# A change to a kernel

A Trainium2 kernel in Tile. Each change is traced through the code before it is run; then its result is given, and at the end why.

## The reference

~~~python
import numpy as np
import jax
import jax.numpy as jnp
def _softmax(x, axis=-1):
    return jax.nn.softmax(x, axis=axis)
def _gelu(x):
    return jax.nn.gelu(x, approximate=True)
def _silu(x):
    return jax.nn.silu(x)
def _sigmoid(x):
    return jax.nn.sigmoid(x)
def _layernorm(x, axis=-1, eps=1e-05):
    m = jnp.mean(x, axis=axis, keepdims=True)
    v = jnp.var(x, axis=axis, keepdims=True)
    return (x - m) / jnp.sqrt(v + eps)
def _scatter_add(tgt, idx, src, axis=0):
    return tgt.at[idx].add(src)
def _segment_sum(src, seg, n):
    return jax.ops.segment_sum(src, seg, n)
kernel_name = 'mk_gnn_resnorm_d1_gnn_r8_3df9fb'
def setup_inputs(seed: int=0):
    np.random.seed(seed)
    _w = jnp.asarray
    def _rec_inputs():
        import jax
        import jax.numpy as jnp
        _gk = jax.random.key(seed)
        x = -0.0006008 + 1.001 * jax.random.normal(jax.random.fold_in(_gk, 1), (6250, 128), jnp.float32)
        src = jax.random.randint(jax.random.fold_in(_gk, 2), (100000,), 0, 6250, jnp.int32)
        dst = jax.random.randint(jax.random.fold_in(_gk, 3), (100000,), 0, 6250, jnp.int32)
        _o = jnp.argsort(dst, stable=True)
        src = src[_o]
        dst = dst[_o]
        edge_attr_128 = 0.000167468 + 1.0002 * jax.random.normal(jax.random.fold_in(_gk, 11), (100000, 128), jnp.float32)
        return (x, src, dst, edge_attr_128)
    x, src, dst, edge_attr_128 = _rec_inputs()
    def _L0_gnn_setup():
        import jax, jax.numpy as jnp
        import numpy as np
        N_NODES = 2500
        N_EDGES = 40000
        D = 128
        LN_EPS = 1e-05
        key = jax.random.key(seed)
        k1, k2, k3, k4 = jax.random.split(key, 4)
        x = jax.random.normal(k1, (N_NODES, D), dtype=jnp.float32)
        edge_index = jax.random.randint(k2, (2, N_EDGES), 0, N_NODES, dtype=jnp.int64)
        edge_attr = jax.random.normal(k3, (N_EDGES, D), dtype=jnp.float32)
        W = jax.random.normal(k4, (3 * D, D), dtype=jnp.float32) / np.sqrt(3 * D)
        b = jnp.zeros((D,), dtype=jnp.float32)
        gamma = jnp.ones((D,), dtype=jnp.float32)
        beta = jnp.zeros((D,), dtype=jnp.float32)
        return {'x': x, 'edge_index': edge_index, 'edge_attr': edge_attr, 'W': W, 'b': b, 'gamma': gamma, 'beta': beta}
    _L0_gnn_all = _L0_gnn_setup()
    _L0_gnn_in = {k: v for k, v in _L0_gnn_all.items() if k in ('W', 'b', 'gamma', 'beta')}
    del _L0_gnn_all
    return {'x': x, 'src': src, 'dst': dst, 'edge_attr_128': edge_attr_128, 'L0_gnn_W': _L0_gnn_in['W'], 'L0_gnn_b': _L0_gnn_in['b'], 'L0_gnn_gamma': _L0_gnn_in['gamma'], 'L0_gnn_beta': _L0_gnn_in['beta']}
def reference(x, src, dst, edge_attr_128, L0_gnn_W, L0_gnn_b, L0_gnn_gamma, L0_gnn_beta):
    import jax
    import jax.numpy as jnp
    def _L0_gnn_ref(x, edge_index, edge_attr, W, b, gamma, beta):
        import jax, jax.numpy as jnp
        import numpy as np
        N_NODES = 2500
        N_EDGES = 40000
        D = 128
        LN_EPS = 1e-05
        row, col = (edge_index[0], edge_index[1])
        msg_in = jnp.concatenate([x[row], x[col], edge_attr], axis=-1)
        h = msg_in @ W + b
        mu = jnp.mean(h, axis=-1, keepdims=True)
        var = jnp.mean(jnp.square(h - mu), axis=-1, keepdims=True)
        h = (h - mu) * jax.lax.rsqrt(var + LN_EPS) * gamma + beta
        msg = jax.nn.relu(h)
        out = jax.ops.segment_sum(msg, row, num_segments=x.shape[0])
        return out
    edge_index = jnp.stack([src, dst])
    x = _layernorm(x + _L0_gnn_ref(x, edge_index, edge_attr_128, L0_gnn_W, L0_gnn_b, L0_gnn_gamma, L0_gnn_beta), axis=-1)
    return x
_drawn_inputs = setup_inputs
def setup_inputs(seed=0):
    import zlib
    import numpy as np
    out = dict(_drawn_inputs(seed))
    spreads = {'L0_gnn_b': (0.0, 0.1), 'L0_gnn_gamma': (1.0, 0.2), 'L0_gnn_beta': (0.0, 0.1)}
    factors = {}
    for name, (base, spread) in spreads.items():
        noise = np.random.default_rng([zlib.crc32(name.encode()), seed]).standard_normal(out[name].shape)
        drawn = base * np.exp(spread * noise) if base else spread * noise
        out[name] = jnp.asarray(drawn.astype(out[name].dtype))
    for name, factor in factors.items():
        out[name] = (out[name] * factor).astype(out[name].dtype)
    return out
~~~

## The kernel

This version passes the check below. Parts that the changes do not touch are left out, as marked.

~~~python
from contextlib import ExitStack
import concourse.bass as bass
import concourse.tile as tile
from concourse import mybir
from concourse._compat import with_exitstack
from concourse.masks import make_identity
F32 = mybir.dt.float32
BF16 = mybir.dt.bfloat16
I32 = mybir.dt.int32
AF = mybir.ActivationFunctionType
ALU = mybir.AluOpType
AX = mybir.AxisListType
P = 128
D = 128
LN_EPS = 1e-5
N = 6250
E = 100000
TILES = 782
LAST = E - (TILES - 1) * P
NB, BN = 50, 125
RUN = 8
# ... lines 22 to 37 stand in the diff
BIG = 1.0e4
def first_tiles():
    out = [0]
    for n, _, _, _ in SPLITS:
        out.append(out[-1] + n)
    assert out[-1] == TILES
    return out
def dram_ap(t, offset, ap):
    return bass.AP(tensor=t.tensor, offset=t.offset + offset, ap=ap)
def col_bc(t, n):
    return t.unsqueeze(2).to_broadcast([t.shape[0], t.shape[1], n])
def row_bc(t, n):
    return t.unsqueeze(1).to_broadcast([t.shape[0], n, t.shape[1]])
def flat(t):
    return t.rearrange("p t d -> p (t d)")
def fast_path(ctx, tc, io, bad_d):
    nc = tc.nc
    first_tile = first_tiles()
    const = ctx.enter_context(tc.tile_pool(name="const", bufs=1))
    dram = ctx.enter_context(tc.tile_pool(name="dram", bufs=1, space=bass.MemoryType.DRAM))
    psum = ctx.enter_context(tc.tile_pool(name="psum", bufs=1, space=bass.MemoryType.PSUM))
    xb_d = [dram.tile([3, hi - lo, D], BF16, name=f"xb_d{k}") for k, (lo, hi) in enumerate(TABLES)]
    drel_d = dram.tile([PIECES, PT * P], BF16, name="drel_d")
    sorted_d = [dram.tile([NB * k * P + n * P, ROW], F32, name=f"sorted{s}")
                for s, (n, k, _, _) in enumerate(SPLITS)]
    tabs = ctx.enter_context(tc.tile_pool(name="tabs", bufs=1))
    place_pool = ctx.enter_context(tc.tile_pool(name="place", bufs=1))
    edge = ctx.enter_context(tc.tile_pool(name="edge", bufs=2))
    early = ExitStack()
    setup = early.enter_context(tc.tile_pool(name="setup", bufs=1))
# ... lines 68 to 93 stand in the diff
    nc.gpsimd.iota(iota_i, pattern=[[1, P]], base=0, channel_multiplier=0)
    part_i = const.tile([P, 1], I32, name="part_i")
    nc.gpsimd.iota(part_i, pattern=[[1, 1]], base=0, channel_multiplier=1)
    ident = const.tile([P, P], F32, name="ident")
    make_identity(nc, ident)
    spare_i = setup.tile([P, TMAX], I32, name="spare_i")
    nc.gpsimd.iota(spare_i, pattern=[[P, TMAX]], base=0, channel_multiplier=1)
    eps = const.tile([P, 1], F32, name="eps")
    nc.vector.memset(eps, LN_EPS)
# ... lines 103 to 128 stand in the diff
    def clear(s, p0, n, queue):
        _, k, f, _ = SPLITS[s]
        parts = 2 * (k * P - f) // RUN
        return queue.dma_start(
            dram_ap(sorted_d[s], 2 * (p0 * k * P + f) * ROW,
                    [[RUN * ROW, parts], [2 * k * P * ROW, n], [1, RUN * ROW]]),
            row_bc(flat(empty[:parts, :, :]), n))
    sgn = const.tile([P, D], F32, name="sgn")
# ... lines 137 to 140 left out
    def signs():
        nc.vector.tensor_scalar(sgn, gamma_bc, 0.0, 2.0, op0=ALU.is_ge, op1=ALU.mult)
        nc.vector.tensor_scalar(sgn, sgn, -1.0, None, op0=ALU.add)
    def weights(j0, j1):
        nc.vector.tensor_reduce(wsum[:, j0:j1], w3[:, j0:j1, :], axis=AX.X, op=ALU.add)
        nc.vector.tensor_scalar(wmean[:, j0:j1], wsum[:, j0:j1], 1.0 / D, None, op0=ALU.mult)
        for j in range(j0, j1):
            nc.vector.scalar_tensor_tensor(w[:, j, :], w3[:, j, :], wmean[:, j:j + 1], sgn,
                                           op0=ALU.subtract, op1=ALU.mult)
    def biases():
        nc.vector.tensor_reduce(wsum[:, 3:4], b_bc.unsqueeze(1), axis=AX.X, op=ALU.add)
        nc.vector.tensor_scalar(wmean[:, 3:4], wsum[:, 3:4], 1.0 / D, None, op0=ALU.mult)
        nc.vector.scalar_tensor_tensor(bias, b_bc, wmean[:, 3:4], sgn, op0=ALU.subtract,
                                       op1=ALU.mult)
    bkt = const.tile([P, TILES], F32, name="bkt")
    bkt_h = const.tile([P, TILES], BF16, name="bkt_h")
    sloc = const.tile([P, TILES], F32, name="sloc")
    src_f = setup.tile([P, TILES], F32, name="src_f")
    def source_blocks(t0, t1):
        c = slice(t0, t1)
        nc.vector.tensor_copy(src_f[:, c], src_i[:, c])
        nc.vector.tensor_scalar(sloc[:, c], src_f[:, c], 0.5, 1.0 / NB, op0=ALU.add, op1=ALU.mult)
        nc.vector.tensor_scalar(sloc[:, c], sloc[:, c], -0.5, MAGIC, op0=ALU.add, op1=ALU.add)
        nc.vector.tensor_scalar(sloc[:, c], sloc[:, c], -MAGIC, None, op0=ALU.add)
        nc.vector.scalar_tensor_tensor(bkt[:, c], sloc[:, c], -float(NB), src_f[:, c],
                                       op0=ALU.mult, op1=ALU.add)
        nc.vector.tensor_copy(bkt_h[:, c], bkt[:, c])
        nc.vector.tensor_scalar(src_f[:, c], bkt[:, c], 0.5, -0.25, op0=ALU.mult, op1=ALU.add)
        nc.vector.tensor_scalar(src_f[:, c], src_f[:, c], MAGIC, None, op0=ALU.add)
        nc.vector.tensor_scalar(src_f[:, c], src_f[:, c], -MAGIC, None, op0=ALU.add)
        for s, (_, k, _, _) in enumerate(SPLITS):
            u0, u1 = max(t0, first_tile[s]), min(t1, first_tile[s + 1])
            if u0 < u1:
                nc.vector.scalar_tensor_tensor(bkt[:, u0:u1], src_f[:, u0:u1],
                                               2.0 * k * P - 2.0, bkt[:, u0:u1],
                                               op0=ALU.mult, op1=ALU.add)
# ... lines 177 to 192 stand in the diff
        nc.vector.tensor_reduce(ends[:, :, 1], dst_f, axis=AX.X, op=ALU.max)
        for h in range(2):
            nc.vector.tensor_scalar(ends[:, h, :], ends[:, h, :], dst_f[:, h, 0:1], None,
                                    op0=ALU.subtract)
        nc.vector.tensor_scalar(ends[:, :, 0], ends[:, :, 0], 0.0, None, op0=ALU.is_lt)
        nc.vector.tensor_scalar(ends[:, :, 1], ends[:, :, 1], WN - 0.5, None, op0=ALU.is_gt)
        for h in range(2):
            nc.vector.tensor_tensor(bad[:HALF, h:h + 1], ends[:, h, 0:1], ends[:, h, 1:2],
                                    op=ALU.add)
# ... lines 202 to 208 stand in the diff
            nc.vector.tensor_scalar(base_t[:, q0:q1], base_f[:, q0:q1], float(lo), float(hi - WN),
                                    op0=ALU.max, op1=ALU.min)
            nc.vector.tensor_scalar(base_c[:, q0:q1], base_t[:, q0:q1], -float(lo), None,
                                    op0=ALU.add)
    def check_bases():
        nc.vector.tensor_tensor(base_t, base_t, base_f, op=ALU.not_equal)
        nc.vector.tensor_reduce(bad[0:1, 3:4], base_t.unsqueeze(1), axis=AX.X, op=ALU.add)
# ... lines 216 to 248 stand in the diff
                if lo <= n0 < hi:
# ... lines 250 to 255 stand in the diff
        nc.vector.memset(r, -1.0)
    def places(s, t0, T):
        cap = SPLITS[s][1] * P
        oh = place_pool.tile([P, NB, TMAX], BF16, name="oh")
        sc = place_pool.tile([P, NB, TMAX], BF16, name="sc")
        far = place_pool.tile([P, NB, TMAX], F32, name="far")
        oh_v, sc_v, far_v = [
# ... lines 263 to 278 stand in the diff
        yield
        nc.vector.tensor_tensor(at, room[s], ps[:, 0:NB], op=ALU.add)
# ... lines 281 to 286 stand in the diff
        for k, (wt, v) in enumerate(((ident_h, sc_v), (ident, far_v))):
            for b in range(0, NB, PG):
                g = min(PG, NB - b)
                nc.tensor.matmul(sums[:, :g * T], wt, flat(v[:, b:b + g, :]),
                                 start=(k == 0 and b == 0), stop=(k == 1 and b + PG >= NB),
                                 skip_group_check=True)
        yield
        pos_t = place_pool.tile([P, TMAX], F32, name="pos")
        pos = pos_t[:, :T]
        nc.vector.tensor_reduce(pos, sums[:, :PG * T].rearrange("p (g t) -> p t g", g=PG),
                                axis=AX.X, op=ALU.add)
        place = place_pool.tile([P, TMAX], F32, name="place")
        nc.vector.scalar_tensor_tensor(place[:, :T], pos, 2.0, bkt[:, t0:t0 + T],
                                       op0=ALU.mult, op1=ALU.add)
        over = place_pool.tile([P, TMAX], F32, name="over")
        nc.vector.tensor_scalar(over[:, :T], pos, cap - 0.5, None, op0=ALU.is_gt)
        other = place_pool.tile([P, TMAX], F32, name="other")
        nc.vector.scalar_tensor_tensor(other[:, :T], spare[:, :T],
                                       float(NB * cap + (t0 - first_tile[s]) * P),
                                       place[:, :T], op0=ALU.add, op1=ALU.subtract)
# ... lines 307 to 312 stand in the diff
            n = place_pool.tile([P, NB], F32, name="n_edges")
            nc.vector.tensor_scalar(n, r, 1.0, None, op0=ALU.add)
            lo = place_pool.tile([P, NB], F32, name="lo")
            nc.vector.tensor_scalar(lo, n, float(f), None, op0=ALU.is_lt)
            nc.vector.scalar_tensor_tensor(lo, n, float(k * P), lo, op0=ALU.is_gt, op1=ALU.add)
            red = place_pool.tile([P, 1], F32, name="red")
            nc.vector.tensor_reduce(red, lo.unsqueeze(1), axis=AX.X, op=ALU.max)
            nc.vector.tensor_tensor(bad[:, 2:3], bad[:, 2:3], red, op=ALU.add)
    HS, DG = 8, 3
    hs_all = [const.tile([P, PT, ROW], F32, name=f"hs{i}") for i in range(HS)]
# ... lines 323 to 344 stand in the diff
        win = edge.tile([P, D], BF16, name="win", bufs=6)
        i = nc.sync.dma_start(win[:3 * WN, :], xb_d[k][:, bass.ds(base, WN), :])
        held["win", q] = win
        return i
    def edge_hot(q):
        if q >= PIECES:
            return
        m = min(PT, TILES - q * PT)
        c0 = q % DG * PT * P
        oh = edge.tile([P, PT * P], BF16, name="ohd", bufs=3)
        nc.vector.tensor_scalar(oh[:, :m * P], held[q // DG][1][:, c0:c0 + m * P], part_w, None,
                                op0=ALU.is_equal)
        held["oh", q] = oh
    def edges(s, q):
        t0 = q * PT
        m = min(PT, TILES - t0)
        c0 = q % DG * PT * P
        eT = held[q // DG][0][:, c0:c0 + m * P]
        oh, win = held.pop(("oh", q)), held.pop(("win", q))
        hs = hs_all[q % HS]
        hp = psum.tile([P, PT, P], F32, name="hp", bufs=2)
        for j in range(m):
            at = slice(j * P, (j + 1) * P)
            nc.tensor.matmul(hp[:, j, :], eT[:, at], w[:, 2, :], start=True, stop=False)
            nc.tensor.matmul(hp[:, j, :], oh[:3 * WN, at], win[:3 * WN, :],
                             start=False, stop=True)
        evict = nc.scalar.copy(hs[:, :m, 0:D], hp[:, :m, :])
        evicts[q] = evict
        with tc.issue_after(evict.ins):
            nc.scalar.copy(hs[:, :m, D], sloc[:, t0:t0 + m])
        for j in range(m):
            t = t0 + j
            parts = P if t < TILES - 1 else LAST
            i = nc.gpsimd.indirect_dma_start(
                out=sorted_d[s][:, :],
                out_offset=bass.IndirectOffsetOnAxis(ap=place_i[:parts, t:t + 1], axis=0),
                in_=hs[:parts, j, :], in_offset=None,
# ... lines 382 to 387 stand in the diff
        late["blk"] = ctx.enter_context(tc.tile_pool(name="blk", bufs=2))
        late["fin"] = ctx.enter_context(tc.tile_pool(name="fin", bufs=2))
    KMAX = max(k for _, k, _, _ in SPLITS)
    MS = 3
    msg_all = [const.tile([P, KMAX, ACW], F32, name=f"msg{i}") for i in range(MS)]
    for m_ in msg_all:
        nc.gpsimd.memset(m_[:, :, D:ACW], 1.0)
    cut = const.tile([P, D], F32, name="cut")
    g2 = const.tile([P, D], F32, name="g2")
    beta2 = const.tile([P, D], F32, name="beta2")
    def cuts():
        t = const.tile([P, D], F32, name="tmp_g")
        nc.vector.tensor_tensor(g2, gamma_bc, sgn, op=ALU.mult)
        nc.vector.tensor_scalar(t, g2, 1.0e-30, None, op0=ALU.max)
        nc.vector.reciprocal(t, t)
        nc.vector.tensor_tensor(t, t, beta_bc, op=ALU.mult)
        nc.vector.tensor_scalar(t, t, -1.0, BIG, op0=ALU.mult, op1=ALU.min)
        nc.vector.tensor_scalar(cut, t, -BIG, None, op0=ALU.max)
        nc.vector.tensor_scalar(t, t, BIG, None, op0=ALU.is_lt)
        nc.vector.tensor_tensor(g2, g2, t, op=ALU.mult)
        nc.vector.tensor_tensor(beta2, beta_bc, t, op=ALU.mult)
    class Block:
        made = 0
        def __init__(self, s, b):
            self.s, self.b, self.k = s, b, SPLITS[s][1]
# ... lines 413 to 423 stand in the diff
                            [[2 * k * ROW, P], [1, 2 * k * ROW]]))
                late["pair"] = pair
            pair = late["pair"]
            self.hl = bass.AP(tensor=pair.tensor, offset=pair.offset + self.b % 2 * ROW,
                              ap=[list(pair.ap[0]), [2 * ROW, k], [1, ROW]])
            self.ohe = blk.tile([P, KMAX, P], F32, name="ohe", bufs=3)
            nc.vector.tensor_tensor(self.ohe[:, :k, :],
                                    self.hl[:, :, D:D + 1].to_broadcast([P, k, P]),
# ... lines 432 to 438 stand in the diff
        def middle(self):
# ... lines 440 to 456 stand in the diff
            std = blk.tile([P, KMAX], F32, name="std")
            nc.scalar.activation(std[:, :k], ss[:, :k], AF.Sqrt, bias=eps, scale=1.0 / D)
            rstd = blk.tile([P, KMAX], F32, name="rstd")
            nc.vector.reciprocal(rstd[:, :k], std[:, :k])
            for (j0, m), sel in zip(self.groups(), sels):
                for j in range(m):
                    nc.vector.scalar_tensor_tensor(self.msg[:, j0 + j, 0:D], sel[:, j, :],
                                                   rstd[:, j0 + j:j0 + j + 1], cut,
                                                   op0=ALU.mult, op1=ALU.max)
        def end(self):
            k, b = self.k, self.b
            pa = psum.tile([P, 512], F32, name="pa")
# ... lines 469 to 473 left out
            else:
                nc.vector.tensor_tensor(acc[:, b, :], acc[:, b, :], pa[:, :ACW], op=ALU.add)
    FG = 5
    def finish(b0):
        fin = late["fin"]
        xs = fin.tile([P, FG, D], F32, name="xs")
        nc.sync.dma_start(flat(xs), io["xblk"][:, b0 * D:(b0 + FG) * D])
        y = fin.tile([P, FG, D], F32, name="y")
        nc.vector.tensor_tensor(y, acc[:, b0:b0 + FG, 0:D], row_bc(g2, FG), op=ALU.mult)
        nc.vector.tensor_tensor(y, y, xs, op=ALU.add)
        st = fin.tile([P, FG, 6], F32, name="fst")
        mv = fin.tile([P, FG, 2], F32, name="fmv")
        for j in range(FG):
            nc.vector.scalar_tensor_tensor(y[:, j, :], beta2, acc[:, b0 + j, D:D + 1], y[:, j, :],
                                           op0=ALU.mult, op1=ALU.add)
            nc.vector.bn_stats(st[:, j, :], y[:, j, :])
            nc.vector.bn_aggr(mv[:, j, :], st[:, j, :])
        std = fin.tile([P, FG], F32, name="fstd")
        nc.scalar.activation(std, mv[:, :, 1], AF.Sqrt, bias=eps)
        rstd = fin.tile([P, FG], F32, name="frstd")
        nc.vector.reciprocal(rstd, std)
        for j in range(FG):
            nc.vector.tensor_scalar(y[:, j, :], y[:, j, :], mv[:, j, 0:1], rstd[:, j:j + 1],
# ... lines 497 to 565 stand in the diff
            return
        if queue:
            x = Block(*queue.pop(0))
            x.begin()
            stage.append(x)
        if len(stage) > 1 or not queue:
            n_mid = [x for x in stage if not hasattr(x, "mid")]
            if n_mid and (len(n_mid) > 1 or not queue):
                n_mid[0].middle()
                n_mid[0].mid = True
        done = [x for x in stage if hasattr(x, "mid")]
        if len(done) > 1 or (done and not queue and len(stage) == len(done)):
            done[0].end()
            stage.remove(done[0])
# ... lines 580 to 608 stand in the diff
                q0 = (i - LAG) * NB // (slots - LAG)
                q1 = (i - LAG + 1) * NB // (slots - LAG)
# ... lines 611 to 624 stand in the diff
    n_done = 0
    while queue or stage:
        step()
        last = [x for x in ended if x.s == n_split - 1]
        while len(last) >= (n_done + 1) * FG:
            finish(n_done * FG)
            n_done += 1
    assert n_done * FG == NB
@with_exitstack
def gnn_resnorm_kernel(ctx, tc, io):
    nc = tc.nc
    keep = ctx.enter_context(tc.tile_pool(name="keep", bufs=1))
    bad_t = keep.tile([1, 1], I32, name="bad_t")
    with ExitStack() as inner:
        fast_path(inner, tc, io, bad_t)
    flag = nc.values_load(bad_t[0:1, 0:1], min_val=0, max_val=1 << 20,
                          skip_runtime_bounds_check_because="a sum of small counts")
    with tc.If(flag > 0):
        with ExitStack() as inner:
            general_path(inner, tc, io)
G_CHUNK = 16
G_GROUP = 4
G_NODES = 8
def general_path(ctx, tc, io):
    nc = tc.nc
    src, dst, ea = io["src"], io["dst"], io["ea"]
    n_rows = -(-(N + P) // P) * P
    zrows = n_rows // P
    const = ctx.enter_context(tc.tile_pool(name="g_const", bufs=1))
    dram = ctx.enter_context(tc.tile_pool(name="g_dram", bufs=1, space=bass.MemoryType.DRAM))
    psum = ctx.enter_context(tc.tile_pool(name="g_psum", bufs=2, space=bass.MemoryType.PSUM))
# ... lines 656 to 658 left out
    groups = [(b0, min(G_NODES, NB - b0)) for b0 in range(0, NB, G_NODES)]
    def by_block(t, b0, n):
        return dram_ap(t, b0 * D, [[NB * D, BN], [D, n], [1, D]])
    x_sb = const.tile([P, NB, D], F32, name="g_x_sb")
    nc.sync.dma_start(flat(x_sb), io["xblk"])
    ident = const.tile([P, P], F32, name="g_ident")
    make_identity(nc, ident)
    wn = const.tile([P, 2, D], F32, name="g_wn")
    nc.scalar.dma_start(wn, io["W"][0:2 * D, :].rearrange("(k p) d -> p k d", p=P))
# ... lines 668 to 678 left out
    before = const.tile([P, P], F32, name="g_before")
    nc.vector.tensor_scalar(before, kmm, 0.0, None, op0=ALU.is_ge)
    spare_i = const.tile([P, 1], I32, name="g_spare_i")
    nc.gpsimd.iota(spare_i, pattern=[[1, 1]], base=N, channel_multiplier=1)
    spare = const.tile([P, 1], F32, name="g_spare")
    nc.vector.tensor_copy(spare, spare_i)
    with tc.tile_pool(name="g_node", bufs=2) as node:
# ... lines 686 to 689 left out
        for b0, n in groups:
            xa = node.tile([P, G_NODES, D], F32, name="g_xa")
            xb = node.tile([P, G_NODES, D], F32, name="g_xb")
            for j in range(n):
                pt = psum.tile([P, G_GROUP, D], F32, name="g_pt")
                nc.tensor.transpose(pt[:, 0, :BN], x_sb[:BN, b0 + j, :], ident[:BN, :BN])
                xT = node.tile([P, D], F32, name="g_xT")
# ... lines 697 to 712 left out
    with tc.tile_pool(name="g_load", bufs=2) as load, tc.tile_pool(name="g_work", bufs=2) as work:
        for e0, parts, n in chunks:
# ... lines 715 to 729 left out
            for j0 in range(0, n, G_GROUP):
# ... lines 731 to 748 left out
                first = work.tile([P, G_GROUP], F32, name="g_first")
# ... lines 750 to 760 left out
                eT = work.tile([P, G_GROUP, P], F32, name="g_eT")
# ... lines 762 to 803 left out
    with tc.tile_pool(name="g_fin", bufs=2) as fin:
# ... lines 805 to 827 left out
def kernel(**inputs):
# ... lines 829 to 838 left out
    xT = xp.reshape(P, NB, D).transpose(2, 1, 0).reshape(D, NB * P)
# ... lines 840 to 843 left out
    srcT = np.pad(src, (0, pad)).reshape(TILES, P).T
    eT = np.pad(ea, ((0, pad), (0, 0))).T
    dstC = np.pad(dst, (0, PIECES * PT * P - E), mode="edge").reshape(PIECES, PT * P)
# ... lines 847 to 854 left out
    io = {k[3:]: nc.dram_tensor(k, v.shape, mybir.dt.from_np(v.dtype), kind="ExternalInput").ap()
          for k, v in arrays.items()}
    io["out"] = nc.dram_tensor("out", (P, NB * D), F32, kind="ExternalOutput").ap()
# ... lines 858 to 861 left out
~~~

## The check

Each version is built for the chip and then run in the instruction-level simulator with its race detector on. The run must end, and the outputs must be finite and agree with the reference within bounds. A version can fail by a data race, a semaphore race, a deadlock, NaN or inf, wrong values, a read of memory that it has not written, or a refusal by the build. The simulator fills memory that was never written with NaN and refuses most reads of bytes that still belong to an earlier tile. Tile gives a tile its slot at its first write; tiles of one tag take their slots in the order in which the code first writes them, while other ready work may be reordered; a deadlock over slots is found when the kernel is built.

## Change 1, to the kernel above

~~~diff
--- before.py
+++ after.py
@@ -22,16 +22,16 @@
 NPAD = 6400
 PT = 4
 WN = 42
-TABLES = [(0, 1024), (512, 6656)]
-FIRST_TABLE = 28
+TABLES = [(0, 512), (0, 1536), (1024, 6656)]
 PIECES = 196
+TABLE_FROM = [0, 13, 40, PIECES]
 HALF = PIECES // 2
-SPLITS = [(160, 4, 312, [16, 48, 48, 48]), (160, 4, 312, [54, 54, 52]), (160, 4, 312, [54, 54, 52]),
-          (160, 4, 312, [54, 54, 52]), (142, 4, 272, [48, 48, 46])]
-TMAX = 54
-PG = 9
+SPLITS = [(208, 5, 424, [8, 24, 56, 60, 60]), (208, 5, 424, [52] * 4), (204, 5, 416, [51] * 4),
+          (162, 4, 316, [54] * 3)]
+EARLY = 22
+TMAX = 60
+PG = 8
 XG = 4
-G = 4
 ROW = 132
 ACW = 130
 MAGIC = 12582912.0
@@ -68,26 +68,28 @@
     proj_pool = early.enter_context(tc.tile_pool(name="proj", bufs=2))
     xT_of = {}
     def load_x(g, k):
-        xT = proj_pool.tile([P, XG * P], F32, name="xT", bufs=4)
+        xT = proj_pool.tile([P, XG * P], F32, name="xT", bufs=3)
         n = min(XG * P, (NPAD if k == 0 else TABLES[-1][1]) - g * XG * P)
         nc.sync.dma_start(xT[:, :n], io[("xT", "xN")[k]][:, g * XG * P:g * XG * P + n])
         xT_of[g, k] = xT
     n0 = SPLITS[0][3][0]
-    src_i = setup.tile([P, TILES], I32, name="src_i")
-    nc.sync.dma_start(src_i[:, :n0], io["srcT"][:, :n0])
-    load_x(0, 1)
-    dst_i = setup.tile([HALF, 2, PT * P], I32, name="dst_i")
-    nc.sync.dma_start(dst_i, io["dstC"])
-    load_x(1, 1)
-    nc.sync.dma_start(src_i[:, n0:], io["srcT"][:, n0:])
     b_bc = const.tile([P, D], F32, name="b_bc")
     gamma_bc = const.tile([P, D], F32, name="gamma_bc")
     beta_bc = const.tile([P, D], F32, name="beta_bc")
     w3 = const.tile([P, 3, D], F32, name="w3")
+    w_in = io["W"].rearrange("(k p) d -> p k d", p=P)
+    src_i = setup.tile([P, TILES], I32, name="src_i")
+    dst_i = setup.tile([HALF, 2, PT * P], I32, name="dst_i")
+    base_i = setup.tile([1, PIECES], I32, name="base_i")
+    nc.scalar.dma_start(w3[:, 1, :], w_in[:, 1, :])
+    nc.sync.dma_start(src_i[:, :n0], io["srcT"][:, :n0])
     nc.scalar.dma_start(gamma_bc, dram_ap(io["gamma"], 0, [[0, P], [1, D]]))
-    nc.scalar.dma_start(w3, io["W"].rearrange("(k p) d -> p k d", p=P))
-    base_i = setup.tile([1, PIECES], I32, name="base_i")
+    load_x(0, 1)
+    nc.scalar.dma_start(dst_i, io["dstC"])
+    nc.sync.dma_start(src_i[:, n0:], io["srcT"][:, n0:])
     nc.scalar.dma_start(base_i, io["base"])
+    nc.scalar.dma_start(w3[:, 2, :], w_in[:, 2, :])
+    nc.scalar.dma_start(w3[:, 0, :], w_in[:, 0, :])
     for t, v in ((b_bc, io["b"]), (beta_bc, io["beta"])):
         nc.scalar.dma_start(t, dram_ap(v, 0, [[0, P], [1, D]]))
     iota_i = const.tile([P, P], I32, name="iota_i")
@@ -103,26 +105,28 @@
     ones_h = const.tile([P, P], BF16, name="ones_h")
     nc.vector.memset(ones_h, 1.0)
     iota_row = const.tile([P, P], F32, name="iota_row")
-    nc.vector.tensor_copy(iota_row, iota_i)
     beside = psum.tile([P, 512], F32, name="beside")
     iota_p, zero_p, at = beside[:, 0:P], beside[:, P:P + 1], beside[:, 2 * P:2 * P + NB]
-    nc.vector.tensor_copy(iota_p, iota_i)
-    nc.vector.memset(zero_p, 0.0)
     part = const.tile([P, 1], F32, name="part")
-    nc.vector.tensor_copy(part, part_i)
     before = const.tile([P, P], BF16, name="before")
-    nc.vector.tensor_scalar(before, iota_row, part, None, op0=ALU.is_gt)
     ident_h = const.tile([P, P], BF16, name="ident_h")
-    nc.vector.tensor_copy(ident_h, ident)
     spare = const.tile([P, TMAX], F32, name="spare")
-    nc.vector.tensor_copy(spare, spare_i)
     part_w = const.tile([P, 1], F32, name="part_w")
     over_w = const.tile([P, 2], F32, name="over_w")
-    nc.vector.tensor_scalar(over_w[:, 0:1], part, WN - 0.5, float(WN), op0=ALU.is_gt, op1=ALU.mult)
-    nc.vector.tensor_scalar(over_w[:, 1:2], part, 2 * WN - 0.5, float(WN), op0=ALU.is_gt,
-                            op1=ALU.mult)
-    nc.vector.tensor_tensor(part_w, part, over_w[:, 0:1], op=ALU.subtract)
-    nc.vector.tensor_tensor(part_w, part_w, over_w[:, 1:2], op=ALU.subtract)
+    def constants():
+        nc.vector.tensor_copy(iota_p, iota_i)
+        nc.vector.tensor_copy(iota_row, iota_i)
+        nc.vector.tensor_copy(part, part_i)
+        nc.vector.memset(zero_p, 0.0)
+        nc.vector.tensor_scalar(before, iota_row, part, None, op0=ALU.is_gt)
+        nc.vector.tensor_copy(spare, spare_i)
+        nc.vector.tensor_scalar(over_w[:, 0:1], part, WN - 0.5, float(WN), op0=ALU.is_gt,
+                                op1=ALU.mult)
+        nc.vector.tensor_scalar(over_w[:, 1:2], part, 2 * WN - 0.5, float(WN), op0=ALU.is_gt,
+                                op1=ALU.mult)
+        nc.vector.tensor_tensor(part_w, part, over_w[:, 0:1], op=ALU.subtract)
+        nc.vector.tensor_tensor(part_w, part_w, over_w[:, 1:2], op=ALU.subtract)
+        nc.vector.tensor_copy(ident_h, ident)
     empty = const.tile([P, RUN, ROW], F32, name="empty")
     nc.gpsimd.memset(empty, 0.0)
     nc.gpsimd.memset(empty[:, :, D:D + 1], 200.0)
@@ -177,16 +181,18 @@
         if t1 == TILES:
             for p0 in range(LAST, P, 32):
                 nc.vector.memset(bkt_h[p0:p0 + 32, TILES - 1:TILES], 99.0)
-    bad = const.tile([P, 4], F32, name="bad")
+    bad = const.tile([P, 5], F32, name="bad")
     nc.vector.memset(bad, 0.0)
     dst_f = setup.tile([HALF, 2, PT * P], F32, name="dst_f")
-    def windows():
-        nc.vector.tensor_copy(flat(dst_f), flat(dst_i))
-        drel = setup.tile([HALF, 2, PT * P], BF16, name="drel")
-        for h in range(2):
-            nc.vector.tensor_scalar(drel[:, h, :], dst_f[:, h, :], dst_f[:, h, 0:1], None,
-                                    op0=ALU.subtract)
-        nc.sync.dma_start(drel_d.rearrange("(p h) e -> p (h e)", h=2), flat(drel))
+    drel = setup.tile([HALF, 2, PT * P], BF16, name="drel")
+    def windows(k):
+        if k == 0:
+            nc.vector.tensor_copy(flat(dst_f), flat(dst_i))
+        else:
+            nc.vector.tensor_scalar(drel[:, k - 1, :], dst_f[:, k - 1, :], dst_f[:, k - 1, 0:1],
+                                    None, op0=ALU.subtract)
+        if k == 2:
+            nc.gpsimd.dma_start(drel_d.rearrange("(p h) e -> p (h e)", h=2), flat(drel))
     def check_windows():
         ends = setup.tile([HALF, 2, 2], F32, name="ends")
         nc.vector.tensor_reduce(ends[:, :, 0], dst_f, axis=AX.X, op=ALU.min)
@@ -202,7 +208,7 @@
     base_f = setup.tile([1, PIECES], F32, name="base_f")
     base_t = setup.tile([1, PIECES], F32, name="base_t")
     base_c = const.tile([1, PIECES], I32, name="base_c")
-    pieces_of = [(0, FIRST_TABLE), (FIRST_TABLE, PIECES)]
+    pieces_of = list(zip(TABLE_FROM, TABLE_FROM[1:]))
     def bases():
         nc.vector.tensor_copy(base_f, base_i)
         for (q0, q1), (lo, hi) in zip(pieces_of, TABLES):
@@ -216,33 +222,35 @@
     xa = tabs.tile([P, NB, 3 * D], BF16, name="xa")
     acc = tabs.tile([P, NB, ACW], F32, name="acc")
     n_proj = [-(-NB // XG), TABLES[-1][1] // (XG * P)]
-    def project_a(g, k):
-        m = min(XG, NB - g * XG) if k == 0 else XG
+    def project(g, k):
+        t0 = g * XG
+        m = min(XG, NB - t0) if k == 0 else XG
         xT = xT_of.pop((g, k))
-        ps = psum.tile([P, 4, P], F32, name="hp", bufs=2)
+        ps = psum.tile([P, XG, P], F32, name=("sel", "tr")[g % 2], bufs=2)
         for j in range(m):
             nc.tensor.matmul(ps[:, j, :], xT[:, j * P:(j + 1) * P], w[:, k, :],
                              start=True, stop=True)
-        xT_of["ps", g, k] = ps
-    def project_b(g, k):
-        t0 = g * XG
-        m = min(XG, NB - t0) if k == 0 else XG
-        ps = xT_of.pop(("ps", g, k))
+        yield
         full = ps[:, :m, :]
         if k == 0:
             o = [xa[:, t0:t0 + m, i * D:(i + 1) * D] for i in range(3)]
-            full_t = proj_pool.tile([P, XG, D], F32, name="full")
+            full_t = proj_pool.tile([P, XG, D], F32, name="full", bufs=2)
             full = full_t[:, :m, :]
             nc.vector.tensor_tensor(full, ps[:, :m, :], row_bc(bias, m), op=ALU.add)
+            yield
         else:
-            xb_t = proj_pool.tile([P, 3, XG, D], BF16, name="xb")
+            xb_t = proj_pool.tile([P, 3, XG, D], BF16, name="xb", bufs=4)
             o = [xb_t[:, i, :, :] for i in range(3)]
         nc.scalar.copy(o[0], full)
-        rest_t = proj_pool.tile([P, XG, D], F32, name="rest")
+        yield
+        rest_t = proj_pool.tile([P, XG, D], F32, name="rest", bufs=2)
         rest = rest_t[:, :m, :]
         nc.vector.tensor_tensor(rest, full, o[0], op=ALU.subtract)
+        yield
         nc.scalar.copy(o[1], rest)
+        yield
         nc.vector.tensor_tensor(o[2], rest, o[1], op=ALU.subtract)
+        yield
         if k == 1:
             n0 = g * XG * P
             for (lo, hi), t in zip(TABLES, xb_d):
@@ -250,6 +258,7 @@
                     nc.sync.dma_start(
                         dram_ap(t, (n0 - lo) * D, [[XG * D, P], [(hi - lo) * D, 3], [1, XG * D]]),
                         xb_t.rearrange("p i t d -> p i (t d)"))
+        yield
     room = [const.tile([P, NB], F32, name=f"room{s}") for s in range(len(SPLITS))]
     place_i = const.tile([P, TILES], I32, name="place_i")
     for r in room:
@@ -263,16 +272,18 @@
             bass.AP(tensor=t.tensor, offset=t.offset, ap=[list(t.ap[0]), [T, NB], [1, T]])
             for t in (oh, sc, far)]
         nc.vector.tensor_tensor(oh_v, row_bc(bkt_h[:, t0:t0 + T], NB),
-                                col_bc(iota_p[:, :NB], T),
-                                op=ALU.is_equal)
+                                col_bc(iota_p[:, :NB], T), op=ALU.is_equal)
+        yield
         nc.vector.tensor_tensor_scan(flat(sc_v), flat(oh_v),
                                      zero_p.to_broadcast([P, NB * T]), 0.0,
                                      op0=ALU.add, op1=ALU.max)
+        yield
         end = place_pool.tile([P, NB + 1], F32, name="end")
         nc.vector.memset(end[:, 0:1], 0.0)
         nc.vector.tensor_copy(end[:, 1:], sc_v[:, :, T - 1])
         cnt = place_pool.tile([P, NB], BF16, name="cnt")
         nc.vector.tensor_tensor(cnt, end[:, 1:], end[:, :NB], op=ALU.subtract)
+        yield
         ps = psum.tile([P, 512], F32, name="pa")
         nc.tensor.matmul(ps[:, 0:NB], before, cnt, start=True, stop=True)
         nc.tensor.matmul(ps[:, NB:2 * NB], ones_h, cnt, start=True, stop=True)
@@ -281,6 +292,7 @@
         nc.vector.tensor_tensor(room[s], room[s], ps[:, NB:2 * NB], op=ALU.add)
         nc.vector.tensor_tensor(at, at, end[:, :NB], op=ALU.subtract)
         nc.vector.tensor_tensor(far_v, oh_v, col_bc(at, T), op=ALU.mult)
+        yield
         nc.vector.tensor_tensor(sc_v, sc_v, oh_v, op=ALU.mult)
         yield
         sums = psum.tile([P, 512], F32, name="pa")
@@ -307,6 +319,10 @@
         nc.vector.tensor_tensor(other[:, :T], other[:, :T], over[:, :T], op=ALU.mult)
         nc.vector.tensor_tensor(place_i[:, t0:t0 + T], place[:, :T], other[:, :T], op=ALU.add)
         yield
+    def check_early():
+        n = place_pool.tile([P, NB], F32, name="n_edges")
+        nc.vector.tensor_scalar(n, room[0], SPLITS[0][2] - 0.5, None, op0=ALU.is_gt)
+        nc.vector.tensor_reduce(bad[:, 4:5], n.unsqueeze(1), axis=AX.X, op=ALU.max)
     def check_rooms():
         for s, r in enumerate(room):
             _, k, f, _ = SPLITS[s]
@@ -323,22 +339,24 @@
     for h in hs_all:
         nc.gpsimd.memset(h[:, :, D:ROW], 0.0)
     held, evicts = {}, {}
-    def edge_loads(q):
+    def edge_loads(q, queue=None):
         if q % DG or q >= PIECES:
             return
         t0 = q * PT
         g = min(DG, PIECES - q)
         eT = edge.tile([P, DG * PT * P], F32, name="eT", bufs=2)
-        cols = min(g * PT * P, (TILES - t0) * P)
-        nc.sync.dma_start(eT[:, :cols], io["eT"][:, t0 * P:t0 * P + cols])
         db = edge.tile([P, DG * PT * P], BF16, name="db", bufs=2)
-        nc.sync.dma_start(db[:, :g * PT * P],
-                          dram_ap(drel_d, q * PT * P, [[0, P], [1, g * PT * P]]))
+        for n in ([(0, g)] if q else [(i, 1) for i in range(g)]):
+            c0, c1 = n[0] * PT * P, min((n[0] + n[1]) * PT * P, (TILES - t0) * P)
+            nc.sync.dma_start(eT[:, c0:c1], io["eT"][:, t0 * P + c0:t0 * P + c1])
+            c1 = (n[0] + n[1]) * PT * P
+            (nc.sync if q else nc.gpsimd).dma_start(
+                db[:, c0:c1], dram_ap(drel_d, t0 * P + c0, [[0, P], [1, c1 - c0]]))
         held[q // DG] = (eT, db)
     def edge_window(q):
         if q >= PIECES:
             return
-        k = int(q >= FIRST_TABLE)
+        k = sum(q >= x for x in TABLE_FROM[1:])
         base = nc.values_load(base_c[0:1, q:q + 1], engines=[mybir.EngineType.SP],
                               min_val=0, max_val=TABLES[k][1] - TABLES[k][0] - WN,
                               skip_runtime_bounds_check_because="kept inside the table")
@@ -382,6 +400,9 @@
             )
             tc.declare_no_dep(i.ins, group=f"scatter{s}", reason="rows of different edges")
             tc.add_to_no_dep_group(f"scatter{s}", i.ins)
+            if q < EARLY:
+                tc.declare_no_dep(i.ins, group="clear", reason="see check_early")
+                tc.add_to_no_dep_group("early", i.ins)
     late = {}
     def open_late():
         early.close()
@@ -413,11 +434,11 @@
             self.msg = msg_all[Block.made % MS]
             Block.made += 1
         def groups(self):
-            return [(j0, min(G, self.k - j0)) for j0 in range(0, self.k, G)]
+            return [(0, self.k)] if self.k <= PT else [(0, 3), (3, self.k - 3)]
         def begin(self):
             blk, k = late["blk"], self.k
             if self.b % 2 == 0:
-                pair = blk.tile([P, 2 * KMAX, ROW], F32, name="hl", bufs=3)
+                pair = blk.tile([P, 2 * KMAX, ROW], F32, name="hl", bufs=2)
                 nc.sync.dma_start(
                     flat(pair[:, :2 * k, :]),
                     dram_ap(sorted_d[self.s], self.b * k * P * ROW,
@@ -432,7 +453,7 @@
                                     row_bc(iota_p, k), op=ALU.is_equal)
             self.ohn = blk.tile([P, KMAX, P], BF16, name="ohn", bufs=3)
             for j0, m in self.groups():
-                tr = psum.tile([P, G, P], F32, name="tr", bufs=2)
+                tr = psum.tile([P, PT, P], F32, name="tr", bufs=2)
                 for j in range(m):
                     nc.tensor.transpose(tr[:, j, :], self.ohe[:, j0 + j, :], ident)
                 nc.scalar.copy(self.ohn[:, j0:j0 + m, :], tr[:, :m, :])
@@ -440,17 +461,23 @@
             blk, k = late["blk"], self.k
             ss = blk.tile([P, KMAX], F32, name="ss")
             sq = blk.tile([P, P], F32, name="sq")
-            sels = []
+            sels, at_end = [], self.s == n_split - 1
             for j0, m in self.groups():
-                sel = psum.tile([P, G, P], F32, name="sel", bufs=2)
+                sel = psum.tile([P, PT, P], F32, bufs=2,
+                                name="hp" if at_end and (self.b + j0) % 2 else "sel")
                 sels.append(sel)
-                nc.tensor.matmul(sel[:, :m, :], ident, self.hl[:, j0:j0 + m, 0:D],
-                                 start=True, stop=False)
+                rows = self.hl[:, j0:j0 + m, 0:D]
+                on_pe = j0 == 0
+                if on_pe:
+                    nc.tensor.matmul(sel[:, :m, :], ident, rows, start=True, stop=False)
                 for j in range(m):
                     for i in range(3):
                         nc.tensor.matmul(sel[:, j, :], self.ohn[:, j0 + j, :],
                                          xa[:, self.b, i * D:(i + 1) * D],
-                                         start=False, stop=(j == m - 1 and i == 2))
+                                         start=not on_pe and i == 0,
+                                         stop=(j == m - 1 and i == 2) if on_pe else i == 2)
+                if not on_pe:
+                    nc.vector.tensor_tensor(sel[:, :m, :], sel[:, :m, :], rows, op=ALU.add)
                 for j in range(m):
                     nc.scalar.activation(sq, sel[:, j, :], AF.Square,
                                          accum_out=ss[:, j0 + j:j0 + j + 1])
@@ -497,69 +524,76 @@
                                     op0=ALU.subtract, op1=ALU.mult)
         nc.sync.dma_start(io["out"][:, b0 * D:(b0 + FG) * D], flat(y))
     n_split = len(SPLITS)
-    def place_parts(s):
-        out, t = [], first_tile[s]
-        for T in SPLITS[s][3]:
-            out.append(lambda t=t, T=T: places(s, t, T))
-            t += T
-        assert t == first_tile[s + 1]
-        return out
     def run(g, n=1):
         for _ in range(n):
             next(g, None)
-    first = places(0, 0, n0)
+    n_step = 8
+    pieces = []
+    for s in range(n_split):
+        t = first_tile[s]
+        for T in SPLITS[s][3]:
+            pieces.append((t / PT, places(s, t, T)))
+            t += T
+        assert t == first_tile[s + 1]
     order = ExitStack()
     order.enter_context(tc.manual_schedule(engines={
         mybir.EngineType.PE, mybir.EngineType.DVE, mybir.EngineType.Activation,
         mybir.EngineType.SP}))
-    for p0 in range(0, NB // 2, 5):
-        clear(0, p0, 5, nc.gpsimd)
-    source_blocks(0, n0)
+    constants()
     signs()
     weights(1, 2)
-    project_a(0, 1)
-    run(first)
+    groups = [project(0, 1)]
+    run(groups[0])
+    first, second = pieces[0][1], pieces[1][1]
+    source_blocks(0, n0)
+    load_x(1, 1)
+    windows(0)
+    run(groups[0], 2)
+    windows(1)
+    edge_loads(0)
     load_x(2, 1)
-    load_x(3, 1)
-    windows()
-    edge_loads(0)
-    project_b(0, 1)
-    project_a(1, 1)
-    run(first, 2)
+    run(groups[0], 1)
+    windows(2)
+    run(groups[0], 2)
     bases()
-    project_b(1, 1)
-    weights(2, 3)
-    run(first, 2)
     for q in range(3):
         edge_window(q)
-    edge_loads(3)
+    load_x(3, 1)
+    run(first, 4)
+    weights(2, 3)
+    groups.append(project(1, 1))
+    run(groups[1], 2)
+    run(first, 2)
     edge_hot(0)
+    run(first)
+    run(groups[1])
+    groups.append(project(2, 1))
+    run(groups[2], 2)
+    source_blocks(n0, 8 * n0)
+    run(first)
     edge_hot(1)
-    source_blocks(n0, TILES)
-    weights(0, 1)
-    biases()
-    place_steps = []
-    for s in range(n_split):
-        t = first_tile[s]
-        for T in SPLITS[s][3]:
-            if t:
-                g = places(s, t, T)
-                if s == 0:
-                    place_steps += [(t + T * k / 4, g, 1) for k in range(4)]
-                else:
-                    place_steps += [(t, g, 2), (t + T / 2, g, 2)]
-            t += T
-        assert t == first_tile[s + 1]
-    side_x = []
-    todo = [(g, 1) for g in range(2, n_proj[1])] + [(g, 0) for g in range(n_proj[0])]
-    for i, x in enumerate(todo):
-        side_x.append(lambda x=x: project_a(*x))
-        def rest(x=x, ahead=todo[i + 2:i + 3]):
-            project_b(*x)
-            for y in ahead:
-                load_x(*y)
-        side_x.append(rest)
-    side_x += [check_windows, check_bases, cuts]
+    run(second, 3)
+    run(groups[1])
+    run(groups[2])
+    todo = [(g, 1) for g in range(3, n_proj[1])] + [(g, 0) for g in range(n_proj[0])]
+    loads = todo[1:]
+    others = {1: lambda: source_blocks(8 * n0, TILES // 2),
+              3: lambda: source_blocks(TILES // 2, TILES),
+              4: lambda: weights(0, 1), 5: biases, 10: check_early, 44: check_windows,
+              45: check_bases, 46: cuts, 48: lambda: open_late()}
+    steps_at = {}
+    for n, (want, g) in enumerate(pieces):
+        if n == 0:
+            continue
+        if n == 1:
+            at_slots = [0, 0, 0, 1, 1]
+        elif want <= first_tile[1] / PT + 1:
+            at_slots = [int(want) - n_step - (2 if n == 2 else 4) + i for i in range(n_step)]
+            at_slots = [max(1, x) for x in at_slots]
+        else:
+            at_slots = [int(want) - 12] * 5 + [int(want) - 7] * 3
+        for x in at_slots:
+            steps_at.setdefault(x, []).append(g)
     queue = []
     def step():
         if not queue and not stage:
@@ -580,29 +614,40 @@
             ended.append(done[0])
     stage, ended = [], []
     LAG = 5
-    n_x, done_x = len(side_x), 0
+    cleared = {s: 0 for s in range(n_split)}
+    def clear_pairs(s, n):
+        for p0 in range(cleared[s], min(cleared[s] + n, NB // 2)):
+            i = clear(s, p0, 1, nc.sync)
+            if s == 0:
+                tc.declare_no_dep(i.ins, group="early", reason="see check_early")
+                tc.add_to_no_dep_group("clear", i.ins)
+            cleared[s] = p0 + 1
     for s, (n_tiles, _, _, _) in enumerate(SPLITS):
         p0, p1 = first_tile[s] // PT, -(-first_tile[s + 1] // PT)
         slots = p1 - p0
         for i in range(slots):
             q = p0 + i
-            edge_loads(q + 4)
+            for g in groups:
+                run(g)
+            edge_loads(q + 3)
             w_in = edge_window(q + 3)
             edge_hot(q + 2)
             edges(s, q)
-            if s + 1 < n_split and 5 <= i < 5 + NB // 2:
+            if s == 0:
+                if todo and (q % 3 if todo[0][1] else q % 2 == 0):
+                    groups = groups[-5:] + [project(*todo.pop(0))]
+                    run(groups[-1])
+                    if loads:
+                        load_x(*loads.pop(0))
+                if q in others:
+                    others[q]()
+                if 2 <= i:
+                    clear_pairs(0, 2)
+            if s + 1 < n_split and i >= slots - 30:
                 with tc.issue_after(w_in.ins):
-                    clear(s + 1, i - 5, 1, nc.sync)
-            ahead = min(16 + 12 * (q + 1), 64 + 5.2 * (q - 3)) if q > 3 else 16 + 12 * (q + 1)
-            while place_steps and place_steps[0][0] <= ahead:
-                run(*place_steps.pop(0)[1:])
-            if s == 0:
-                want = min(n_x, int(1.4 * (i + 1)))
-                for _ in range(want - done_x):
-                    side_x.pop(0)()
-                done_x = want
-            if s == 0 and not side_x and not late:
-                open_late()
+                    clear_pairs(s + 1, 1)
+            for g in steps_at.pop(q, []):
+                run(g)
             if s > 0 and i == LAG:
                 queue += [(s - 1, b) for b in range(NB)]
             if s > 0 and i >= LAG:
@@ -611,14 +656,16 @@
                 for _ in range(q1 - q0):
                     step()
         if s == 0:
+            assert not todo and late
             order.close()
+    assert not steps_at and all(cleared[s] == NB // 2 for s in cleared)
     check_rooms()
     total = psum.tile([P, 512], F32, name="pa")
     ones_f = const.tile([P, 1], F32, name="ones_f")
     nc.vector.memset(ones_f, 1.0)
-    nc.tensor.matmul(total[0:1, 0:4], ones_f, bad, start=True, stop=True)
+    nc.tensor.matmul(total[0:1, 0:5], ones_f, bad, start=True, stop=True)
     bad_n = const.tile([1, 1], F32, name="bad_n")
-    nc.vector.tensor_reduce(bad_n, total[0:1, 0:4].unsqueeze(1), axis=AX.X, op=ALU.add)
+    nc.vector.tensor_reduce(bad_n, total[0:1, 0:5].unsqueeze(1), axis=AX.X, op=ALU.add)
     nc.vector.tensor_copy(bad_d, bad_n)
     ended.clear()
     queue += [(n_split - 1, b) for b in range(NB)]
~~~

### Trace

1. The hunks in order.
- Constants: three `TABLES`, `TABLE_FROM`, four splits with k = 5, 5, 5, 4, `EARLY = 22`, `TMAX = 60`, `PG = 8`.
- Loads: `xT` bufs 3; `w3` in three DMAs; `dst_i` on the scalar queue.
- `constants()` wraps the DVE set-up.
- `bad` has 5 columns; `windows(k)` is three calls, with the `drel_d` store only in `k == 2`, on gpsimd.
- `pieces_of` comes from `TABLE_FROM`.
- `project` is a generator on PSUM tags `sel`/`tr`; new bufs for `full`, `xb`, `rest`.
- `places` gains yields; `check_early` is new.
- `edge_loads(0)` is split per piece, its `db` loads on gpsimd; `edge_window` picks among three tables.
- No-dep groups `clear`/`early`.
- `Block`: groups 3+2, `hl` bufs 2, a DVE add for the second group, tag `hp` at the end.
- The schedule, the clears and the final sum are rewritten.

2. Sizes. Tiles: 208+208+204+162 = 782. Split starts 0, 208, 416, 620 are multiples of 4; slots are 52, 52, 51, 41. `PG * T` is at most 480, inside the 512 of `pa`. `clear` parts: 2·216/8 = 54, 2·224/8 = 56, 2·196/8 = 49, all exact. PSUM: `beside` 1, `pa` 1, `hp` 2, `sel` 2, `tr` 2 = 8 banks; `[P, XG, P]` and `[P, PT, P]` are both 2048 bytes. Bucket means are 532, 532, 522 and 413 edges with spread near 23 and 20, more than four spreads from the bounds 424..640, 416..640 and 316..512. The SBUF total cannot be formed, since some tiles stand in lines left out.

3. Who writes `drel_d` before its first read? The only printed writer is
`if k == 2: nc.gpsimd.dma_start(drel_d.rearrange(...), flat(drel))`.
The reader in `edge_loads` is
`(nc.sync if q else nc.gpsimd).dma_start(db[:, c0:c1], dram_ap(drel_d, t0 * P + c0, ...))`.
The new call order is `windows(0)`, `run(groups[0], 2)`, `windows(1)`, `edge_loads(0)`, `load_x(2, 1)`, `run(groups[0], 1)`, `windows(2)`.
`windows(0)` converts `dst_i`. `windows(1)` writes `drel[:, 0, :]` in SBUF only. `edge_loads(0)` then has g = 3 and traces three loads with c0 = 0, 512, 1024, reading elements 0 to 1535 of `drel_d`, rows 0 to 2.

4. Does anything put the store ahead of those loads? Tile draws its dependencies from the access history in traced order. At the loads `drel_d` has no writer, so they carry no read-after-write wait. The store comes later and is a write after those reads, so it waits for them. Both being on the gpsimd queue adds nothing in the right direction: the loads are traced first, and the Trainium skill, "DMA: Bandwidth & Descriptors", states that one queue does not order dependent DMAs anyway. The old code had `windows()`, store included, directly before `edge_loads(0)`; that wait went with the removed block. So the three loads read DRAM that has never been written, on every schedule.

5. Where the bytes go if the load itself is let through. `edge_hot(0)` reads `held[0][1][:, 0:512]` with `is_equal` against `part_w`. NaN equals nothing, so `oh` is zero and pieces 0 to 2, 1536 edges, lose the `x[col]` term. No check reads `db`: `check_windows` works on `dst_f`, so `bad` stays zero and the general path does not cover it. `edge_loads(3)` at q = 0 is traced after `windows(2)` and is ordered properly.

6. Projections. For k = 1 the steps are matmul, copy, subtract, copy, subtract, store: six. Group 0 gets 1+2+1+2 = 6 before `edge_window(0)`, so table 0 is written. Group 1 has 4 steps before the loop and stores at q = 1; group 2 has 3 and stores at q = 2. Table 1 is first read by `edge_window(13)` at q = 10. The ten remaining k = 1 groups start at q = 1, 2, 4, 5, …, 13, 14, the last store is at q = 19, and table 2 is first read at q = 37. The thirteen k = 0 groups start at q = 16 to 40, after `weights(0, 1)` at 4 and `biases` at 5, and end their six working steps at q = 45, before `open_late()` at 48. `groups[-5:]` drops a group only after six newer ones, nine slots later at the fastest for one started in the loop. Each `ps` is last read two slots after its matmul, and two tags with two slots each cover that. The fourth `xT` load needs only group 0's matmuls, traced earlier.

7. Places. The generator has eight steps. `first` gets 4+2+1+1 = 8 before the loop. `second` gets 3, then five at slots 0, 0, 0, 1, 1, ready for `edges(0, 2)`. Piece 2 (tiles 32 to 87) runs at 1, 1, 1, 1, 2, 3, 4, 5, appended after `second`; `others[1]` supplies `source_blocks(64, 391)` earlier in that slot. Piece 3 runs at 10 to 17 for want 22, piece 4 at 25 to 32 for 37, piece 5 at 40 to 47 for 52, piece 6 at 53 and 58 for 65. The last, want 182, runs at 170 and 175. No two generators overlap on the single-slot `oh`, `sc`, `far` tags.

8. Early scatters against the clears. Clears of split 0 write rows of rank 424 and up, traced at q = 2 to 14. `check_early` at q = 10 runs before piece 3's steps, so `room[0]` covers tiles 0 to 87, exactly 22 pieces. The mean count there is 88·128/50 = 225, so early ranks stay far below 424 and the bytes are disjoint. Scatters from q = 22 are outside the group and are traced after all clears. How the race detector treats the whole-tensor `out=sorted_d[s][:, :]` of an indirect DMA, the Trainium skill does not say; a race report here is possible, and it would come later than step 4. Later splits get 30 slots for 25 pairs, with `w_in` defined since q+3 < 196.

9. `Block.middle` with k = 5. Group (0, 3) keeps one `start=True` identity matmul over three columns of tiles. In group (3, 2) each j starts at i = 0 and stops at i = 2. The Trainium skill, "PSUM — Partial Sum Buffer", says a start clears bits of the bank and not data; j = 0 is complete when j = 1 starts. The DVE add has one PSUM input and an fp32 output, which is legal. `hl` with two slots: `begin` of block 4 needs pair 0, last read in `middle` of block 1 two steps earlier. `msg_all` and `ohe` are sized by `KMAX` = 5.

10. Edge loads in the loop. `edge_loads(6)` at q = 3 takes the slot freed by `edges(0, 2)`, and `edge_hot(6)` follows at q = 4. All five `bad` columns are covered by the memset.

11. Weighing. No printed line shows a space, operand or slot failure at build. The certain fault is the read of `drel_d` rows 0 to 2 by `edge_loads(0)` ahead of the only store in `windows(2)`; it is met in the prologue on every schedule. The race report of step 8 is only possible and later. Should the load pass unreported, the NaN in `db` or wrong values from step 5 would follow. The forecast is a failure on a read of memory never written.

Verdict before the run: it reads memory that it has not written, or goes out of bounds (chance of passing: 4 in 100).

### Result

The version produced NaN or inf.

~~~text
NonfiniteError: drel_d_70 has 65536 nan elements, 100%
~~~

## Trying a fix

Steps 3 and 4 already found this fault. The message names `drel_d_70`; its 65536 NaN elements, 100%, are 128 partitions times the 512 columns of one per-piece `db` load in `edge_loads(0)`. A repair has to trace that call after the store in `windows(2)`.

~~~diff
--- before.py
+++ after.py
@@ -551,8 +551,8 @@
     run(groups[0], 2)
     windows(1)
-    edge_loads(0)
     load_x(2, 1)
     run(groups[0], 1)
     windows(2)
+    edge_loads(0)
     run(groups[0], 2)
     bases()
~~~

With the store traced first, the three `db` loads carry a wait on its completion, and `windows(1)` and `windows(2)` have filled both halves of `drel`. No tile or byte is added, and `edge_hot(0)` still comes later. What remains is what the first fault hid: a race report between the early scatters and the clears, or a wrong value in the five-tile blocks. Passing is more likely than not. Chance of passing: 77 in 100.

The patched version passed the check.

The run confirms that tracing `edge_loads(0)` below `windows(2)` removes the NaN; the patched version was not run on a chip. The patch cures the fault, since the `db` loads now depend on the store. It gives up the earlier place of the three `eT` loads, which need no `drel_d` and now follow `load_x(2, 1)` on SP. Moving only the `db` loads would also do. The race report that the forecast feared did not appear.

## Why change 1 failed

The rule: outside loops, and without a manual dependency, a load of a DRAM tile gets a wait on a store only if the store is traced before it. The order of calls decides it. Before the change, `windows()`, store included, stood directly before `edge_loads(0)`.

A chip would be harmed too (not run): `edge_hot` would build `oh` for the first pieces from stale DRAM bytes, and no printed check reads `db`.

The trace in hindsight. Steps 3 and 4 decided it and hold. The checker reported the read as NaN in the DRAM tile itself, so the wrong values of step 5 were not reached. Step 11 and the verdict named the right read but the wrong class of failure: the result was NaN, not a refused read of unwritten memory.

Step 6 is false in "Each `ps` is last read two slots after its matmul": that holds for k = 1; for k = 0 the last read is the bias add, one slot after.

Step 2 left the SBUF total open, which rests on left-out lines, and step 8 left open a race report on the early scatters. The build found room. The patched version keeps the `clear` and `early` groups and draws no race report in the simulator.

To carry over. When a producer is split into several calls and interleaved with other work, find the call that holds the store to the DRAM tile and check that every load that needs the bytes of that store is traced after that call.
